# A change to a kernel

A Trainium2 kernel in raw Bass. Each change is traced through the code before it is run; then its result is given, and at the end why.

## The inputs

The reference program's inputs, by name, type and shape:

~~~text
x: float32 [8, 128, 512]
ctx_4096: float32 [8, 128, 512]
mask_BxSxS2_bk0: bool [8, 128, 128]
L0_attn_Wqkv: float32 [512, 384]
L0_attn_bqkv: float32 [384]
L0_attn_Wo: float32 [128, 512]
L0_attn_bo: float32 [512]
L0_xattn_position_bias: float32 [32, 128, 128]
L0_xattn_ln_weight: float32 [512]
L0_xattn_w_q: float32 [4096, 512]
L0_xattn_w_k: float32 [4096, 512]
L0_xattn_w_v: float32 [4096, 512]
L0_xattn_w_out: float32 [512, 4096]
L0_ffn_base_W: float32 [512, 512]
L0_ffn_router_W: float32 [8, 512]
L0_ffn_lora_A: float32 [8, 512, 16]
L0_ffn_lora_B: float32 [8, 16, 512]
~~~

## The kernel

This version passes the check below. Parts that the changes do not touch are left out, as marked.

~~~python
from contextlib import ExitStack
import concourse.bass as bass
from concourse import mybir
ALU = mybir.AluOpType
ACT = mybir.ActivationFunctionType
AX = mybir.AxisListType
F32 = mybir.dt.float32
F32R = mybir.dt.float32r
P = 128
B = 8
C = 512
KC = C // P
T = B * P
HEADS = 32
PAIR = 2
GROUPS = HEADS // PAIR
# ... lines 17 to 26 stand in the diff
SCORE_SCALE = float(P) ** -0.5
LORA_SCALE = 32 / 16
SLOTS = 7
A11_AT, S_C, S_D, A_LAST = slice(0, 1), slice(1, 3), slice(3, 5), slice(5, 7)
PIECE = PAIR * C
QKA, WV, WO, QKB = range(4)
Q_COLS, K_COLS = slice(0, C), slice(C, 2 * C)
# ... lines 34 to 40 left out
def decoder_kernel(nc, x, ctx_t, mask, w_qkv, b_qkv, w_o, b_o, ln_w, pos_bias, weights, w_base, w_routed, w_lora_b,
                   out):
    with ExitStack() as ctx:
        base = [-(-nc.sbuf_base // 64) * 64]
        def region(size):
            at = base[0]
            base[0] += -(-size // 32) * 32
            return at
        def put(name, at, shape, dt=F32):
            return nc.alloc_sbuf_tensor_at(name, shape, dt, offset=at)
# ... lines 51 to 55 left out
        def sem(name):
            return ctx.enter_context(nc.semaphore(name))
        KB = 1024
        acc = sb("acc", [P, B, C])
        ctx_at, x_at = region(56 * KB), region(56 * KB)
# ... lines 61 to 63 left out
        for name, at in (("ctx", ctx_at), ("x", x_at)):
# ... lines 65 to 75 left out
        rows = put("rows", rows_at, [P, B, C])
        xt = [put("xt_hi", x_at, [P, KC, T], F32R), put("xt_lo", x_at + 16 * KB, [P, KC, T], F32R)]
# ... lines 78 to 88 left out
        mask_raw = put("mask_raw", rows_at + 14 * KB, [P, B, P], mask.dtype)
        kt, qt = st
        v = put("v", turn_at, [P, PAIR, B, P])
        wo = [put("wo_hi", w_at + 14 * KB, [P, PAIR, C], F32R), put("wo_lo", w_at + 18 * KB, [P, PAIR, C], F32R)]
        wo_last = [put("wo_last_hi", w_at, [P, PAIR, C], F32R), put("wo_last_lo", w_at + 4 * KB, [P, PAIR, C], F32R)]
        raw_o = raw[1][:, :, :].rearrange("p a n -> p (a n)")
        probs = [put(f"probs{j + 1}", ctx_at + 4 * KB * j, [P, B, P]) for j in range(PAIR)]
        first_probs = [put(f"first_probs{j + 1}", w_at + 14 * KB + 4 * KB * j, [P, B, P]) for j in range(PAIR)]
        probs_t = [put("probs_t1", ctx_at + 8 * KB, [P, 4, B, QUAD]), put("probs_t2", w_at + 22 * KB, [P, 4, B, QUAD])]
        by_block = [t[:, :, :].rearrange("p b n -> p (b n)").rearrange("p (c b q) -> p c b q", c=4, b=B)
# ... lines 99 to 109 stand in the diff
        ident = sb("ident", [P, P])
        earlier = sb("earlier", [P, NE, NE])
        minus_half = sb("minus_half", [P, 2, HALF])
        stats = sb("stats", [P, B, 6])
        mean_var = sb("mean_var", [P, B, 2])
        spread = sb("spread", [P, 2, B])
        rstd = sb("rstd", [P, 2, B])
# ... lines 117 to 125 left out
        logits = sb("logits", [P, B, NE])
        gates = sb("gates", [P, B, NE])
        rank = sb("rank", [P, B, NE])
        top = sb("top", [P, B])
        top_sum = sb("top_sum", [P, B])
        assert base[0] <= nc.sbuf_usable_end
        beats, ties = (probs_t[0][:, n, :, :].rearrange("p b (e j) -> p (b e) j", j=NE) for n in (0, 1))
# ... lines 133 to 151 stand in the diff
        small_loaded = sem("small_loaded")
        b_o_loaded = sem("b_o_loaded")
        ctx_loaded = [sem(f"ctx_loaded{s}") for s in range(4)]
        raw_loaded = [sem(f"raw_loaded{p}") for p in range(2)]
        mask_loaded = sem("mask_loaded")
        bias_loaded = sem("bias_loaded")
        ffn_loaded = sem("ffn_loaded")
# ... lines 159 to 175 left out
        rows_ready = sem("rows_ready")
        rows_ready_v = sem("rows_ready_v")
        rows_t_done = sem("rows_t_done")
        xt_hi_ready = sem("xt_hi_ready")
        xt_lo_ready = sem("xt_lo_ready")
# ... lines 181 to 218 left out
        probs_t1_copied = sem("probs_t1_copied")
# ... lines 220 to 223 left out
        out_added = sem("out_added")
        ffn_hi_ready = sem("ffn_hi_ready")
        ffn_lo_ready = sem("ffn_lo_ready")
        routed_done = sem("routed_done")
# ... lines 228 to 235 stand in the diff
        result_ready = sem("result_ready")
        def half(i):
            return slice(HALF * i, HALF * (i + 1))
        def spans(layer, i):
            return 2 * layer + i + 2
        def cols(i, n=P):
            return slice(n * i, n * (i + 1))
# ... lines 243 to 246 left out
        def _(sp):
            for b in range(HALF):
                sp.dma_start(acc[:, b, :], x[:, b, :]).then_inc(x_loaded[b], 16)
            sp.dma_start(raw_a[:, QKV_COLS], w_qkv).then_inc(raw_qkv_loaded, 16)
            for b in range(HALF, B):
                sp.dma_start(acc[:, b, :], x[:, b, :]).then_inc(x_loaded[b], 16)
# ... lines 253 to 261 left out
            def fetch_out(g):
                for i in range(PAIR):
                    sp.dma_start(raw_o[:, cols(i, C)], weights[g, WO, :, cols(i, C)]).then_inc(raw_loaded[1], 16)
            def fetch_ctx(n, slot, k, j):
                sp.dma_start(tok_raw[OF_CTX][:, slot, :, :],
                             ctx_t[:, 2 * k:2 * k + 2, cols(j, BANK)]).then_inc(ctx_loaded[n], 16)
# ... lines 268 to 302 left out
            sp.wait_ge(rows_t_done, 4 * KC)
# ... lines 304 to 325 left out
            def load_keys(g, j):
                sp.wait_ge(scores_done, 2 * PAIR * (g - 1) + 2 * j + 4)
                sp.dma_start(kt[:, j, :, :].rearrange("p j n -> p (j n)"),
                             keys[g, :, cols(j, T)]).then_inc(k_loaded[j], 16)
# ... lines 330 to 362 left out
            store_blocks(0, 1)
            load_probs_t(0, 1)
            fetch_queries(2)
            next_out(1)
# ... lines 367 to 378 stand in the diff
                load_values(g)
                load_keys(g + 1, 1)
                store_blocks(g, 0)
                load_probs_t(g, 0)
# ... lines 383 to 398 left out
            for b in range(B):
                sp.wait_ge(result_ready, b + 1)
                sp.dma_start(out[:, b, :], acc[:, b, :]).then_inc(stored, 16)
            sp.wait_ge(stored, 16 * B)
        @block.gpsimd
        def _(pool):
# ... lines 405 to 413 left out
            pool.affine_select(out=earlier[:, :, :], in_=earlier[:, :, :], compare_op=ALU.is_gt, fill=0.0, base=0,
                               pattern=[[1, NE], [-1, NE]], channel_multiplier=0).then_inc(consts_ready, 1)
# ... lines 416 to 421 left out
            def root(layer, h, count):
                n = 2 if layer == 1 else 1
                pool.wait_ge(spread_ready, count)
# ... lines 425 to 434 left out
            def sum_weights(p, m, free=None):
# ... lines 436 to 440 left out
                pool.tensor_tensor(s[:, 1, :], a21, a22, ALU.add).then_inc(w_made[p], 1)
                pool.wait_ge(w_made[p], 4 * m + 1)
                pool.tensor_tensor(s[:, 2, :], s[:, 1, :], a11, ALU.subtract).then_inc(w_made[p], 1)
# ... lines 444 to 446 left out
                pool.tensor_tensor(s[:, 3, :], a12, s[:, 2, :], ALU.subtract).then_inc(w_made[p], 1)
                pool.tensor_tensor(s[:, 4, :], a11, a21, ALU.subtract).then_inc(w_made[p], 1)
# ... lines 449 to 453 left out
            def add_mask(g, j):
# ... lines 455 to 457 left out
                pool.tensor_tensor(bias_mask[j][:, :, :], mask_add[:, :, :],
                                   bias[:, j, :].unsqueeze(1).to_broadcast([P, B, P]),
                                   ALU.add).then_inc(bias_mask_ready, 1)
            def low_out(g, to=wo):
                pool.wait_ge(wo_hi_ready, g + 1)
                pool.tensor_tensor(to[1][:, :, :].rearrange("p j n -> p (j n)"), raw_o,
                                   to[0][:, :, :].rearrange("p j n -> p (j n)").bitcast(F32),
                                   ALU.subtract).then_inc(wo_lo_ready, 1)
# ... lines 466 to 468 left out
            pool.wait_ge(xt_hi_ready, KC + 1)
            sum_weights(0, 0)
            pool.wait_ge(w_o_hi_ready, 1)
            pool.tensor_tensor(wq[1][:, OUT_COLS], raw_a[:, OUT_COLS], wq[0][:, OUT_COLS].bitcast(F32),
                               ALU.subtract).then_inc(w_o_lo_ready, 1)
# ... lines 474 to 489 left out
            def normalise_probs(g, j, last=False, of=probs):
                for i in range(2):
# ... lines 492 to 495 left out
                    elif not isinstance(s, int) or s:
                        pool.wait_ge(blocks_turned, 2 * s - 1 + i)
                    pool.tensor_tensor(weighed[i][:, :, :], of[j][:, half(i), :],
                                       row_scale[:, j, half(i)].unsqueeze(2).to_broadcast([P, HALF, P]),
                                       ALU.mult).then_inc(probs_ready, 1)
            add_mask(1, 0)
            normalise_probs(0, 0, of=first_probs)
            sum_for_queries(1)
            normalise_probs(0, 1, of=first_probs)
            add_mask(1, 1)
# ... lines 506 to 512 stand in the diff
                if not last:
                    sum_for_queries(g + 1)
                if then is not None:
                    then()
                normalise_probs(g, 0, last)
                if last:
                    low_out(g, wo_last)
                normalise_probs(g, 1, last)
                if not last:
# ... lines 522 to 530 left out
            root(2, slice(2, HALF), 7)
            root(2, half(1), 8)
        @block.tensor
        def _(pe):
            def three_pass(out_ap, pairs, start=True, stop=True, again=False):
                n = len(pairs) * 3
                k = 0
                for lhs, rhs in pairs:
                    for a, b in ((0, 0), (0, 1), (1, 0)):
                        ins = pe.matmul(out_ap, lhs[a], rhs[b], start=start and k == 0, stop=stop and k == n - 1,
# ... lines 541 to 571 stand in the diff
                    ins.then_inc(rows_t_done, 1)
            def turn_first_rows():
                for k in range(2):
                    pe.wait_ge(rows_ready, k + 1)
                    for c in range(KC):
                        for b in (2 * k, 2 * k + 1):
                            ins = pe.transpose(ROWS_T[0][c][:, cols(b)], rows[:, b, cols(c)], ident[:, :])
                        if k == 1:
                            ins.then_inc(rows_t_done, 1)
            def follow_rows(out_ap, lhs, i):
                for c in range(KC):
                    pe.wait_ge(xt_lo_ready, KC * i + c + 1)
# ... lines 584 to 611 left out
            def weigh_values(s, values_of, turned_probs, halves=(0, 1)):
                for i in halves:
                    pe.wait_ge((probs_t0_copied, probs_t1_copied)[i], s + 1)
# ... lines 615 to 621 left out
            def own_out(i):
                pe.wait_ge(ot_lo_ready, i + 1)
                pe.wait_ge(w_o_lo_ready, 1)
                for b in range(HALF * i, HALF * (i + 1)):
                    if i:
                        pe.wait_ge(out_added, b - HALF + 1)
                    elif b == len(SC):
                        pe.wait_ge(values_copied, 2)
                    three_pass(OWN_OUT[b][:, :], [([s[:, cols(b)] for s in ot0], w_o_s)]).then_inc(out_done, 1)
            def project(n, p, m, of, slots=range(SLOTS), odd=False, same=False, follow=None):
                y, other = (QK[1], QK[0]) if odd else (QK[0], QK[1])
                for s in slots:
# ... lines 634 to 648 left out
                    three_pass(to[:, :],
                               [([h[:, s, cols(k)] for h in w[p]], [h[:, s, k, :] for h in tok[of]])
                                for k in range(2)], start=s in (0, 1, 5), again=True).then_inc(product_done, 1)
            def project_ctx(n, slots=range(SLOTS), **kw):
                project(n, n % 2, n // 2, OF_CTX, slots, odd=n % 2 == 1, **kw)
            def head_scores(g, j, banks=SC):
                s = PAIR * g + j + 1
                if j == 0 and (not isinstance(g, int) or g):
                    pe.wait_ge(out_added, B * g - 2)
# ... lines 658 to 662 left out
            def weigh_head_values(g, j, halves=(0, 1), last=False):
                s = PAIR * g + j + 1
                banks = VO if last and j else TO
                pe.wait_ge(v_loaded, 64 * g + 64)
                if not last:
                    pe.wait_ge(probs_t_loaded[j], 64 * g + 64)
                if banks is TO:
                    pe.wait_ge(ot_lo_ready, 2 * s)
                if j == 0:
                    pe.wait_ge(out_added, B * g + HALF)
                for i in halves:
                    if last:
                        pe.wait_ge((probs_t0_copied, probs_t1_copied)[i], 1 + j + 1)
                    if banks is VO:
                        pe.wait_ge(out_added, B * g + 6 + i + 1)
                    for t in range(HALF):
                        b = HALF * i + t
                        ins = pe.matmul(banks[i][:, cols(t)], v[:, j, b, :], probs_t[j][:, :, b, :], start=True, stop=True)
                    ins.then_inc(pv_done, 1)
            def turn_last_probs(j):
                for i in range(2):
                    pe.wait_ge(probs_ready, 2 * (HEADS - 1 + j) + i + 1)
                    if j:
                        pe.wait_ge((probs_t0_copied, probs_t1_copied)[i], 2)
# ... lines 687 to 689 left out
            def project_out(g, some=range(B)):
                pe.wait_ge(wo_lo_ready, g + 1)
                for b in some:
                    if b == 0:
                        pe.wait_ge(ot_lo_ready, 2 + 2 * PAIR * g + 3)
                        pe.wait_ge(out_added, B * (g + 1))
# ... lines 696 to 699 left out
                    elif b >= 6:
                        pe.wait_ge(out_added, B * (g + 1) + b - 5)
# ... lines 702 to 710 left out
            pe.wait_ge(xt_lo_ready, 2 * KC)
# ... lines 712 to 773 left out
            pair(GROUPS - 1, last=True)
            def last_out():
                g = GROUPS - 1
                def part(b, j):
                    return three_pass(LAST_OUT[b][:, :], [([s[:, j, cols(b)] for s in ot], [s[:, j, :] for s in wo_last])],
# ... lines 779 to 794 stand in the diff
                    part(b, 0)
# ... lines 796 to 847 stand in the diff
                for c in range(KC):
                    act.wait_ge(rows_t_done, 2 * KC * layer + KC * i + c + 1)
                    act.activation(xt[0][:, c, cols(i, BANK)], ROWS_T[layer][c][:, :], ACT.Copy,
                                   scale=1.0).then_inc(xt_hi_ready, 1)
            def take_rows(i):
                for c in range(KC):
                    act.wait_ge(rows_t_done, 2 * KC + KC * i + c + 1)
                    slot = ((0, 5), (6, 3))[i][c // 2]
                    act.activation(tok_raw[OF_X][:, slot, c % 2, :], ROWS_T[1][c][:, :], ACT.Copy,
                                   scale=ln_w_cols[:, c:c + 1]).then_inc(x_rows_copied, 1)
            def normalise(layer, i, some, last=True, ready=None):
                act.wait_ge(rstd_ready, ready or spans(layer, i))
                for b in some:
                    scale = rstd_rms[:, b:b + 1] if layer == 1 else rstd[:, 0, b:b + 1]
                    ins = act.activation(rows[:, b, :], acc[:, b, :], ACT.Identity, scale=scale, bias=shift[:, b:b + 1])
                if last:
                    ins.then_inc(rows_ready, 1)
# ... lines 865 to 871 left out
            def copy_probs_t(s, to):
                act.wait_ge(probs_turned, 2 * s + 1)
                act.copy(to[:, half(0), :], tiles(TO[0])).then_inc(probs_t0_copied, 1)
            def split_out(s, to, halves=(0, 1), banks=TO):
                for i in halves:
                    act.wait_ge(pv_done, 2 * s + i + 1)
                    act.copy(to(i), banks[i][:, :]).then_inc(ot_hi_ready, 1)
            def split_head_out(g, j, banks=TO):
                split_out(PAIR * g + j + 1, lambda i: ot[0][:, j, cols(i, BANK)], banks=banks)
# ... lines 881 to 888 left out
            def ctx_high(slot):
# ... lines 890 to 894 left out
                act.copy(tok[OF_CTX][0][:, slot, :, :], tok_raw[OF_CTX][:, slot, :, :]).then_inc(ctx_hi_ready, 1)
            def x_high(slot):
# ... lines 897 to 900 left out
                act.copy(tok[OF_X][0][:, slot, :, :], tok_raw[OF_X][:, slot, :, :]).then_inc(x_hi_ready, 1)
            def high(p, m, part, free=None):
# ... lines 903 to 908 left out
                at = (A11_AT, S_C, S_D, A_LAST)[part]
                of = (raw[p][:, 0:1, :], w_sum[p][:, S_C, :], w_sum[p][:, S_D, :], last_raw[p])[part]
                act.copy(w[p][0][:, at, :], of).then_inc(w_hi_ready[p], 1)
            def take(n, which, to, odd=False):
# ... lines 913 to 916 left out
                act.copy(to[:, i, j, :], (y, other, y, y)[which][:, :]).then_inc(act_took, 1)
            act.wait_ge(raw_qkv_loaded, 16)
            for part in range(3):
                act.copy(w_qkv_s[0][:, :, cols(part)], raw_qkv_s[:, :, cols(part)]).then_inc(w_qkv_hi_ready, 1)
# ... lines 921 to 925 left out
            act.copy(wq[0][:, OUT_COLS], raw_a[:, OUT_COLS]).then_inc(w_o_hi_ready, 1)
# ... lines 927 to 930 left out
            act.wait_ge(rows_t_done, 2 * KC)
# ... lines 932 to 1012 left out
            def high_out(g, to=wo):
                act.wait_ge(raw_loaded[1], 32 * (GROUPS + g + 1))
                act.copy(to[0][:, :, :].rearrange("p j n -> p (j n)"), raw_o).then_inc(wo_hi_ready, 1)
# ... lines 1016 to 1031 left out
            def pair(g, then=None, first=False, last=False):
# ... lines 1033 to 1049 left out
                for i in range(2):
                    exponentials(PAIR * g + 2, 1, probs[1], i)
                if not last:
                    high_for_queries(g + 1, (2, 3))
                if last:
                    act.wait_ge(product_done, SLOTS * (FIRST + GROUPS))
                    high_out(g, wo_last)
                    copy_last_probs(0)
                else:
                    act.wait_ge(out_done, B * (g + 1))
                    high_out(g)
# ... lines 1061 to 1068 stand in the diff
                act.copy(probs_t[j][:, :, half(0), :].rearrange("p a b q -> p b a q"),
                         QK[0][:, :].rearrange("p (b a q) -> p b a q", b=HALF, a=4)).then_inc(probs_t0_copied, 1)
            pair(1, first=True)
            for g in range(2, 2 + FFN_PARTS):
                pair(g, lambda: high_ffn(g - 2))
            with act.Fori(2 + FFN_PARTS, GROUPS - 1) as g:
                pair(g)
            pair(GROUPS - 1, last=True)
# ... lines 1077 to 1097 stand in the diff
                dve.wait_ge(out_done, B * n + b + 1)
                of = (banks or OUT)[b]
                dve.tensor_tensor(acc[:, b, :], of[:, :], acc[:, b, :], ALU.add).then_inc(out_added, 1)
            def row_stats(layer, b):
                if layer == 0:
                    dve.wait_ge(x_loaded[b], 16)
                else:
                    dve.wait_ge(out_added, (0, 0, B * GROUPS)[layer] + b + 1)
                dve.bn_stats(stats[:, b, :], acc[:, b, :]).then_inc(stats_step, 1)
# ... lines 1107 to 1111 left out
            def spreads(layer, h):
                var = mean_var[:, h, 1]
                dve.wait_ge(stats_step, B * layer + h.stop)
# ... lines 1115 to 1125 left out
            def normalise(h, count, signal=rows_ready):
                dve.wait_ge(rstd_ready, count)
                for b in range(h.start, h.stop):
                    ins = dve.tensor_scalar(rows[:, b, :], acc[:, b, :], mean_var[:, b, 0:1], rstd[:, 0, b:b + 1],
                                            ALU.subtract, ALU.mult)
                ins.then_inc(signal, 1)
            def add_normalised(i):
                h = half(i)
                dve.wait_ge(rstd_ready, spans(1, i))
                dve.tensor_scalar(gain[:, h], rstd[:, 0, h], 1.0, None, ALU.add)
                dve.tensor_tensor(offset[:, h], neg_mean[:, h], rstd[:, 0, h], ALU.mult).then_inc(norm_step, 1)
                dve.wait_ge(norm_step, i + 1)
                dve.wait_ge(rows_ready, spans(1, i))
# ... lines 1139 to 1142 left out
            def split_rows(layer, i, chunks=range(KC)):
                of_layer = {0: 0, 2: 1}[layer]
                for c in chunks:
                    dve.wait_ge(xt_hi_ready, 2 * KC * of_layer + KC * i + c + 1)
                    of, hi = ROWS_T[layer][c][:, :], xt[0][:, c, cols(i, BANK)].bitcast(F32)
                    dve.tensor_tensor(xt[1][:, c, cols(i, BANK)], of, hi, ALU.subtract).then_inc(xt_lo_ready, 1)
            def take_scores(g, j, i, banks=SC, to=probs):
# ... lines 1150 to 1155 left out
                dve.tensor_tensor(to[j][:, half(i), :], tiles(banks[i]), bias_mask[j][:, half(i), :],
                                  ALU.add).then_inc(scores_biased, 1)
# ... lines 1158 to 1161 left out
            def own_probs(i):
# ... lines 1163 to 1165 left out
                dve.tensor_tensor(probs0[:, half(i), :], probs0[:, half(i), :],
                                  inv[:, 0, half(i)].unsqueeze(2).to_broadcast([P, HALF, P]),
                                  ALU.mult).then_inc(probs_ready, 1)
            def row_scales(g, j, i):
# ... lines 1170 to 1173 left out
                dve.tensor_tensor(row_scale[:, j, half(i)], inv[:, j, half(i)], has_key[:, half(i)],
                                  ALU.mult).then_inc(scale_ready, 1)
            def copy_probs_t(s, to):
                dve.wait_ge(probs_turned, 2 * s + 2)
                dve.tensor_copy(to[:, half(1), :], tiles(TO[1])).then_inc(probs_t1_copied, 1)
# ... lines 1179 to 1183 left out
            def copy_last_probs(j):
                dve.wait_ge(probs_turned, 2 + 2 * j + 2)
                dve.tensor_copy(probs_t[j][:, :, half(1), :].rearrange("p a b q -> p b a q"),
                                QK[1][:, :].rearrange("p (b a q) -> p b a q", b=HALF, a=4)).then_inc(probs_t1_copied, 1)
            def split_out(s, hi, lo, halves=(0, 1), banks=TO):
                for i in halves:
                    dve.wait_ge(ot_hi_ready, 2 * s + i + 1)
                    dve.tensor_tensor(lo(i), banks[i][:, :], hi(i).bitcast(F32), ALU.subtract).then_inc(ot_lo_ready, 1)
            def split_own_out(i):
                split_out(0, lambda i: ot0[0][:, cols(i, BANK)], lambda i: ot0[1][:, cols(i, BANK)], (i,))
            def split_head_out(g, j, halves=(0, 1), banks=TO):
                split_out(PAIR * g + j + 1, lambda i: ot[0][:, j, cols(i, BANK)], lambda i: ot[1][:, j, cols(i, BANK)],
                          halves, banks)
            def low(p, m, part):
                at = (A11_AT, S_C, S_D, A_LAST)[part]
# ... lines 1199 to 1202 left out
                dve.tensor_tensor(w[p][1][:, at, :], of, w[p][0][:, at, :].bitcast(F32),
                                  ALU.subtract).then_inc(w_lo_ready[p], 1)
# ... lines 1205 to 1329 left out
            def x_sum(*which):
                t = tok_raw[OF_X]
                dve.wait_ge(x_rows_copied, 2 * KC)
                for i in which:
# ... lines 1334 to 1336 left out
                    dve.tensor_tensor(t[:, to, :, :], t[:, a, :, :], t[:, b, :, :], ALU.subtract).then_inc(x_made, 1)
            def x_lows(*some):
                for slot in some:
                    dve.wait_ge(x_hi_ready, HIGH_X.index(slot) + 1)
                    dve.tensor_tensor(tok[OF_X][1][:, slot, :, :], tok_raw[OF_X][:, slot, :, :],
                                      tok[OF_X][0][:, slot, :, :].bitcast(F32), ALU.subtract).then_inc(x_lo_ready, 1)
# ... lines 1343 to 1345 left out
            def masks(i):
                if i == 0:
                    dve.wait_ge(mask_loaded, 16)
                    dve.tensor_scalar(mask_add[:, :, :], mask_raw[:, :, :], -1.0, -MASKED, ALU.add,
                                      ALU.mult).then_inc(mask_ready, 1)
# ... lines 1351 to 1444 left out
                add_out(g, 7)
            pair(1, first=True)
            with dve.Fori(2, GROUPS - 1) as g:
                pair(g)
# ... lines 1449 to 1487 stand in the diff
                ins.then_inc(route_step, 1)
# ... lines 1489 to 1498 stand in the diff
                                  ALU.subtract).then_inc(logits_ready, 1)
                dve.wait_ge(gates_exp, i + 1)
                flat = gates[:, h, :].rearrange("p t e -> p (t e)")
                others = gates[:, h, :].unsqueeze(2).to_broadcast([P, HALF, NE, NE])
                own = flat.unsqueeze(2).to_broadcast([P, HALF * NE, NE]).rearrange("p (t e) j -> p t e j", e=NE)
                beats4 = beats[:, :, :].rearrange("p (t e) j -> p t e j", e=NE)
                ties4 = ties[:, :, :].rearrange("p (t e) j -> p t e j", e=NE)
                before = earlier[:, :, :].unsqueeze(1).to_broadcast([P, HALF, NE, NE])
                chained(dve.tensor_tensor(beats4, others, own, ALU.is_gt))
                chained(dve.tensor_tensor(ties4, others, own, ALU.is_equal))
                chained(dve.tensor_tensor(ties4, ties4, before, ALU.mult))
                chained(dve.tensor_tensor(beats[:, :, :], beats[:, :, :], ties[:, :, :], ALU.add))
                chained(dve.tensor_reduce(rank[:, h, :].rearrange("p t e -> p (t e)"), beats[:, :, :], AX.X, ALU.add))
                chained(dve.scalar_tensor_tensor(out=logits[:, h, :], in0=rank[:, h, :], scalar=1.5,
                                                 in1=gates[:, h, :], op0=ALU.is_lt, op1=ALU.mult))
                chained(dve.tensor_reduce(top_sum[:, h], logits[:, h, :], AX.X, ALU.add))
                chained(dve.reciprocal(top[:, h], top_sum[:, h]))
# ... lines 1516 to 1544 stand in the diff
    import numpy as np
    import concourse.bacc as bacc
    from concourse.bass_utils import run_bass_kernel_spmd
    def chunked(a):
# ... lines 1549 to 1558 left out
    routed = np.zeros((C, ROUTED), f)
# ... lines 1560 to 1586 left out
~~~

## The check

Each version is built for the chip and then run in the instruction-level simulator with its race detector on. The run must end, and the outputs must be finite and agree with the reference within bounds. A version can fail by a data race, a semaphore race, a deadlock, NaN or inf, wrong values, a read of memory that it has not written, or a refusal by the build. The simulator fills memory that was never written with NaN and refuses most reads of bytes that still belong to an earlier tile.

## Change 1, to the kernel above

~~~diff
--- before.py
+++ after.py
@@ -17,10 +17,13 @@
 HALF = B // 2
 BANK = 512
 QUAD = 32
-FFN_PARTS = 4
 NE, NR = 8, 16
 ROUTED = NE * NR + NE
-ROUTED_AT = 256
+WIDE = NE + C
+FFN_AT = (0, 2 * WIDE, 4 * WIDE, 4 * WIDE + KC * NE * NR + C)
+FFN_PARTS = 3
+NEAR = 256
+NEAR_BASE, FAR = slice(0, NEAR - NE), slice(NEAR - NE, C)
 QKV_COLS, OUT_COLS = slice(0, KC * 3 * P), slice(KC * 3 * P, KC * 3 * P + C)
 EPS = 1e-5
 MASKED = -1e30
@@ -99,11 +102,12 @@
                     for t in probs]
         weighed = [put("weighed0", w_at + 26 * KB, [P, HALF, P]), put("weighed1", rows_at + 14 * KB, [P, HALF, P])]
         ot = [put("ot_hi", ctx_at + 12 * KB, [P, PAIR, T], F32R), put("ot_lo", ctx_at + 20 * KB, [P, PAIR, T], F32R)]
-        ffn_cols = KC * C + KC * ROUTED + C
+        ffn_cols = FFN_AT[-1]
         ffn = [put("ffn_hi", ctx_at + 28 * KB, [P, ffn_cols], F32R),
                put("ffn_lo", ctx_at + 42 * KB, [P, ffn_cols], F32R)]
         ffn_raw = put("ffn_raw", ctx_at + 42 * KB, [P, ffn_cols])
-        mid = probs[0]
+        wide_gates = probs[0]
+        mid_raw = put("mid_raw", ctx_at + 20 * KB, [P, T])
         b_qkv_cols = sb("b_qkv_cols", [P, 3])
         ln_w_cols = sb("ln_w_cols", [P, KC])
         has_key = sb("has_key", [P, B])
@@ -133,19 +137,20 @@
         raw_qkv_s = raw_a[:, QKV_COLS].rearrange("p (c n) -> p c n", c=KC)
         w_qkv_s = [t[:, QKV_COLS].rearrange("p (c n) -> p c n", c=KC) for t in wq]
         w_o_s = [t[:, OUT_COLS] for t in wq]
-        base_s = [t[:, 0:KC * C].rearrange("p (c n) -> p c n", c=KC) for t in ffn]
-        routed_s = [t[:, KC * C:KC * (C + ROUTED)].rearrange("p (c n) -> p c n", c=KC) for t in ffn]
-        lora_b_s = [t[:, KC * (C + ROUTED):ffn_cols] for t in ffn]
+        base_s = [t[:, 0:KC * WIDE].rearrange("p (c n) -> p c n", c=KC) for t in ffn]
+        lora_a_s = [t[:, KC * WIDE:KC * (WIDE + NE * NR)].rearrange("p (c n) -> p c n", c=KC) for t in ffn]
+        lora_b_s = [t[:, ffn_cols - C:ffn_cols] for t in ffn]
         keys = nc.dram_tensor("keys", [GROUPS, P, PAIR * T], F32).ap()
         values = nc.dram_tensor("values", [GROUPS, QUAD, PAIR * B, 4, 4, QUAD], F32).ap()
         by_blocks = nc.dram_tensor("by_blocks", [PAIR, 4, QUAD, 4, B * QUAD], F32).ap()
         bank = [ctx.enter_context(nc.psum_tensor(f"bank{i}", [P, BANK], F32)) for i in range(8)]
         QK, SC, TO, VO = bank[0:2], bank[2:4], bank[4:6], bank[6:8]
-        ROWS_T = (SC + TO, SC + TO, QK + TO)
+        ROWS_T = (SC + TO, SC + TO)
+        LAST_ROWS_T = (QK, VO, SC, SC)
         OWN_OUT = (SC + VO) * 2
         OUT = VO + TO + SC + VO
         LAST_OUT = (SC + QK + TO) + SC
-        BASE = SC + QK
+        FAR_OUT = QK + VO
         x_loaded = [sem(f"x_loaded{b}") for b in range(B)]
         raw_qkv_loaded = sem("raw_qkv_loaded")
         raw_o_loaded = sem("raw_o_loaded")
@@ -228,8 +233,10 @@
         route_step = sem("route_step")
         logits_ready = sem("logits_ready")
         gates_exp = sem("gates_exp")
-        mid_ready = sem("mid_ready")
-        mid_turned = sem("mid_turned")
+        gates_wide = sem("gates_wide")
+        gates_turned = sem("gates_turned")
+        mid_done = sem("mid_done")
+        mid_made = sem("mid_made")
         mid_hi_ready = sem("mid_hi_ready")
         mid_lo_ready = sem("mid_lo_ready")
         ffn_done = sem("ffn_done")
@@ -367,12 +374,17 @@
             fetch_bias(2)
             sp.wait_ge(k_stored, 16 * (GROUPS - 2))
             def fetch_ffn(i):
-                quarter, n = ffn_cols // FFN_PARTS, 0
-                for src, width in ((w_base, KC * C), (w_routed, KC * ROUTED), (w_lora_b, C)):
-                    lo, hi = max(n, quarter * i), min(n + width, quarter * (i + 1))
-                    if lo < hi:
-                        sp.dma_start(ffn_raw[:, lo:hi], src[:, lo - n:hi - n]).then_inc(ffn_loaded, 16)
-                    n += width
+                at = ffn_raw[:, FFN_AT[i]:FFN_AT[i + 1]]
+                routed = w_routed.rearrange("p (c n) -> p c n", c=KC)
+                if i < 2:
+                    wide = at.rearrange("p (c n) -> p c n", c=2)
+                    sp.dma_start(wide[:, :, NE:WIDE], w_base.rearrange("p (c n) -> p c n", c=KC)[:, 2 * i:2 * i + 2, :]
+                                 ).then_inc(ffn_loaded, 16)
+                    sp.dma_start(wide[:, :, 0:NE], routed[:, 2 * i:2 * i + 2, NE * NR:ROUTED]).then_inc(ffn_loaded, 16)
+                else:
+                    sp.dma_start(at[:, 0:KC * NE * NR].rearrange("p (c n) -> p c n", c=KC),
+                                 routed[:, :, 0:NE * NR]).then_inc(ffn_loaded, 16)
+                    sp.dma_start(at[:, KC * NE * NR:], w_lora_b).then_inc(ffn_loaded, 16)
             def refill(g, ffn_part=None, ahead=2):
                 load_keys(g + 1, 0)
                 sp.wait_ge(pv_done, 2 * PAIR * g + 2)
@@ -506,7 +518,7 @@
             low_out(0)
             def low_ffn(i):
                 pool.wait_ge(ffn_hi_ready, i + 1)
-                at = cols(i, ffn_cols // FFN_PARTS)
+                at = slice(FFN_AT[i], FFN_AT[i + 1])
                 pool.tensor_tensor(ffn[1][:, at], ffn_raw[:, at], ffn[0][:, at].bitcast(F32),
                                    ALU.subtract).then_inc(ffn_lo_ready, 1)
             def pair(g, then=None, last=False):
@@ -541,31 +553,18 @@
                                         skip_group_check=again)
                         k += 1
                 return ins
-            def turn_last_rows():
-                for k in range(2):
-                    pe.wait_ge(rows_ready, 6 + k)
-                    pe.wait_ge(rows_ready_v, 2 + k)
-                    for c in range(KC):
-                        if k == 0 and c in (0, 2):
-                            pe.wait_ge(out_added, B * GROUPS + 4 + c)
-                        for b in (2 * k, 2 * k + 1):
-                            ins = pe.transpose(ROWS_T[2][c][:, cols(b)], rows[:, b, cols(c)], ident[:, :])
-                        if k == 1:
-                            ins.then_inc(rows_t_done, 1)
             def turn_rows(layer, i):
                 if i == 0 and layer:
                     pe.wait_ge(out_added, B)
-                pe.wait_ge(rows_ready, spans(layer, i) + (layer == 2))
-                if layer == 2:
-                    pe.wait_ge(rows_ready_v, 4)
-                elif layer == 0:
+                pe.wait_ge(rows_ready, spans(layer, i))
+                if layer == 0:
                     pe.wait_ge(rows_ready_v, 1)
                 for c in range(KC):
                     if i:
                         if layer == 1:
                             pe.wait_ge(x_rows_copied, c + 1)
                         else:
-                            pe.wait_ge(xt_lo_ready, (0, 0, 2 * KC)[layer] + c + 1)
+                            pe.wait_ge(xt_lo_ready, c + 1)
                     for t in range(HALF):
                         ins = pe.transpose(ROWS_T[layer][c][:, cols(t)],
                                            rows[:, HALF * i + t, cols(c)], ident[:, :])
@@ -779,16 +778,19 @@
                                       start=(j == 0), stop=(j == 1))
                 turn_last_probs(1)
                 weigh_head_values(g, 0, last=True)
-                weigh_head_values(g, 1, last=True)
+                weigh_head_values(g, 1, (0,), last=True)
                 pe.wait_ge(wo_lo_ready, GROUPS)
                 pe.wait_ge(out_added, B * g + 6)
                 pe.wait_ge(scores_biased, 2 * HEADS + 2)
                 pe.wait_ge(ot_lo_ready, 2 * HEADS - 1)
                 for b in range(HALF):
+                    if b == 3:
+                        pe.wait_ge(probs_t1_copied, 1 + PAIR)
                     part(b, 0)
                 pe.wait_ge(ot_lo_ready, 2 * HEADS + 1)
                 for b in range(HALF):
                     part(b, 1).then_inc(out_done, 1)
+                weigh_head_values(g, 1, (1,), last=True)
                 for b in range(HALF, B):
                     if b >= 6:
                         pe.wait_ge(out_added, B * GROUPS + b - 6 + 1)
@@ -796,52 +798,89 @@
                 pe.wait_ge(ot_lo_ready, 2 * HEADS + 2)
                 for b in range(HALF, B):
                     part(b, 1).then_inc(out_done, 1)
-            last_out()
-            def routed(i):
-                for pair_of in range(2):
+                    if b == 5:
+                        turn_last_rows(0)
+            def turn_last_rows(p):
+                if p < 2:
+                    pe.wait_ge(rows_ready_v, 2 + p)
+                pe.wait_ge(rows_ready, (6, 7, 8, 8)[p])
+                if p == 0:
+                    pe.wait_ge(out_added, B * GROUPS + HALF)
+                elif p == 2:
+                    pe.wait_ge(mid_made, 1)
+                elif p == 3:
+                    pe.wait_ge(xt_lo_ready, 2 * KC + 2 * p)
+                for m in range(2):
+                    for c in (2 * m, 2 * m + 1):
+                        for b in (2 * p, 2 * p + 1):
+                            ins = pe.transpose(LAST_ROWS_T[p][m][:, cols(2 * (c % 2) + b % 2)], rows[:, b, cols(c)],
+                                               ident[:, :])
+                    ins.then_inc(rows_t_done, 1)
+            def near_bank(t, at=slice(0, NEAR)):
+                return TO[t // 2][:, NEAR * (t % 2) + at.start:NEAR * (t % 2) + at.stop]
+            def near(i, some):
+                for t in some:
+                    b = HALF * i + t
+                    if i:
+                        pe.wait_ge(result_ready, 2 * (t // 2) + 2)
+                    else:
+                        pe.wait_ge(out_added, B * GROUPS + HALF + t // 2 + 1)
                     for c in range(KC):
-                        if pair_of == 0:
-                            pe.wait_ge(xt_lo_ready, 2 * KC + KC * i + c + 1)
-                        for n in range(2):
-                            ins = three_pass(VO[n][:, slice(ROUTED_AT * pair_of, ROUTED_AT * pair_of + ROUTED)],
-                                             [([s[:, c, cols(HALF * i + 2 * pair_of + n)] for s in xt],
-                                               [s[:, c, :] for s in routed_s])], start=(c == 0), stop=(c == KC - 1))
+                        pe.wait_ge(xt_lo_ready, 2 * KC + 2 * (b // 2) + c // 2 + 1)
+                        ins = three_pass(near_bank(t), [([s[:, c, cols(b)] for s in xt],
+                                                         [s[:, c, 0:NEAR] for s in base_s])],
+                                         start=(c == 0), stop=(c == KC - 1))
+                if some[-1] == HALF - 1:
                     ins.then_inc(routed_done, 1)
-            def base_out(i, some):
+            def far(i, some):
                 for t in some:
                     b = HALF * i + t
                     if i:
                         pe.wait_ge(result_ready, t + 1)
-                    elif t >= len(SC):
-                        pe.wait_ge(xt_lo_ready, 2 * KC * 2)
-                    three_pass(BASE[t][:, :],
-                               [([s[:, c, cols(b)] for s in xt], [s[:, c, :] for s in base_s])
-                                for c in range(KC)], stop=False)
-            def turn_mids(i):
-                pe.wait_ge(mid_ready, i + 1)
+                    three_pass(FAR_OUT[t][:, 0:FAR.stop - FAR.start],
+                               [([s[:, c, cols(b)] for s in xt], [s[:, c, NEAR:WIDE] for s in base_s])
+                                for c in range(KC)])
+            def mids(i):
+                if i == 0:
+                    pe.wait_ge(out_added, B * GROUPS + 7)
+                three_pass(SC[0][:, :], [([s[:, c, :] for s in lora_a_s], [s[:, c, cols(i, BANK)] for s in xt])
+                                         for c in range(KC)]).then_inc(mid_done, 1)
+            def turn_gates(i):
+                if i == 0:
+                    pe.wait_ge(out_added, B * (GROUPS + 1))
+                pe.wait_ge(gates_wide, i + 1)
                 for t in range(HALF):
-                    ins = pe.transpose(TO[i][:, cols(t)], mid[:, HALF * i + t, :], ident[:, :])
-                ins.then_inc(mid_turned, 1)
-            def lora(i):
+                    ins = pe.transpose(SC[1][:, cols(t)], wide_gates[:, HALF * i + t, :], ident[:, :])
+                ins.then_inc(gates_turned, 1)
+            def lora(i, some):
                 pe.wait_ge(mid_lo_ready, i + 1)
-                for t in range(HALF):
+                for t in some:
                     b = HALF * i + t
-                    three_pass(BASE[t][:, :], [([s[:, 0, cols(b)] for s in ot], lora_b_s)],
-                               start=False).then_inc(ffn_done, 1)
-            turn_last_rows()
+                    three_pass(near_bank(t, slice(NE, NEAR)),
+                               [([s[:, 0, cols(b)] for s in ot], [s[:, NEAR_BASE] for s in lora_b_s])],
+                               start=False, again=True)
+                    three_pass(FAR_OUT[t][:, 0:FAR.stop - FAR.start],
+                               [([s[:, 0, cols(b)] for s in ot], [s[:, FAR] for s in lora_b_s])],
+                               start=False, again=True).then_inc(ffn_done, 1)
+            last_out()
             pe.wait_ge(ffn_lo_ready, FFN_PARTS)
-            routed(0)
-            pe.wait_ge(out_added, B * (GROUPS + 1))
-            base_out(0, (0,))
-            turn_rows(2, 1)
-            base_out(0, (1, 2, 3))
-            turn_mids(0)
-            routed(1)
-            lora(0)
-            base_out(1, (0, 1, 2))
-            turn_mids(1)
-            base_out(1, (3,))
-            lora(1)
+            near(0, (0,))
+            turn_last_rows(1)
+            near(0, (1, 2, 3))
+            mids(0)
+            far(0, (0, 1))
+            turn_gates(0)
+            far(0, (2, 3))
+            turn_last_rows(2)
+            lora(0, (0, 1, 2))
+            turn_last_rows(3)
+            lora(0, (3,))
+            near(1, (0, 1, 2, 3))
+            mids(1)
+            far(1, (0, 1))
+            turn_gates(1)
+            far(1, (2, 3))
+            lora(1, (0, 1, 2, 3))
         @block.scalar
         def _(act):
             def split_rows(layer, i):
@@ -1061,8 +1100,8 @@
                 if then is not None:
                     then()
             def high_ffn(i):
-                act.wait_ge(ffn_loaded, 16 * (1, 2, 4, 6)[i])
-                at = cols(i, ffn_cols // FFN_PARTS)
+                act.wait_ge(ffn_loaded, 32 * (i + 1))
+                at = slice(FFN_AT[i], FFN_AT[i + 1])
                 act.copy(ffn[0][:, at], ffn_raw[:, at]).then_inc(ffn_hi_ready, 1)
             def copy_last_probs(j):
                 act.wait_ge(probs_turned, 2 + 2 * j + 1)
@@ -1077,21 +1116,29 @@
             copy_last_probs(1)
             split_head_out(GROUPS - 1, 0)
             split_head_out(GROUPS - 1, 1, VO)
-            normalise(2, 0, (0,), ready=6)
-            normalise(2, 0, (2,), ready=7)
-            def split_last_rows(i):
-                for c in range(KC):
-                    act.wait_ge(rows_t_done, 4 * KC + KC * i + c + 1)
-                    act.activation(xt[0][:, c, cols(i, BANK)], ROWS_T[2][c][:, :], ACT.Copy,
+            def split_last_rows(p):
+                for m in range(2):
+                    act.wait_ge(rows_t_done, 4 * KC + 2 * p + m + 1)
+                    act.activation(xt[0][:, 2 * m:2 * m + 2, cols(p, 2 * P)],
+                                   LAST_ROWS_T[p][m][:, :].rearrange("p (c n) -> p c n", c=2), ACT.Copy,
                                    scale=1.0).then_inc(xt_hi_ready, 1)
-            split_last_rows(0)
-            normalise(2, 1, (4, 5), ready=8)
-            split_last_rows(1)
-            for i in range(2):
+            def exp_gates(i):
                 act.wait_ge(logits_ready, i + 1)
                 act.activation(gates[:, half(i), :], logits[:, half(i), :], ACT.Exp).then_inc(gates_exp, 1)
-                act.wait_ge(mid_turned, i + 1)
-                act.copy(ot[0][:, 0, cols(i, BANK)], TO[i][:, :]).then_inc(mid_hi_ready, 1)
+            def high_mid(i):
+                act.wait_ge(mid_made, i + 1)
+                act.copy(ot[0][:, 0, cols(i, BANK)], mid_raw[:, cols(i, BANK)]).then_inc(mid_hi_ready, 1)
+            normalise(2, 0, (0,), ready=6)
+            split_last_rows(0)
+            normalise(2, 0, (2,), ready=7)
+            split_last_rows(1)
+            exp_gates(0)
+            normalise(2, 1, (4, 5, 6, 7), ready=8)
+            high_mid(0)
+            split_last_rows(2)
+            split_last_rows(3)
+            exp_gates(1)
+            high_mid(1)
         @block.vector
         def _(dve):
             def add_out(n, b, banks=None):
@@ -1449,39 +1496,41 @@
             pair(GROUPS - 1, last=True)
             copy_last_probs(1)
             split_head_out(GROUPS - 1, 0)
-            split_head_out(GROUPS - 1, 1, banks=VO)
-            def normalise_last(some, count):
+            split_head_out(GROUPS - 1, 1, (0,), VO)
+            def normalise_last(b, count):
                 dve.wait_ge(rstd_ready, count)
-                for b in some:
-                    ins = dve.tensor_scalar(rows[:, b, :], acc[:, b, :], mean_var[:, b, 0:1], rstd[:, 0, b:b + 1],
-                                            ALU.subtract, ALU.mult)
-                ins.then_inc(rows_ready_v, 1)
+                dve.tensor_scalar(rows[:, b, :], acc[:, b, :], mean_var[:, b, 0:1], rstd[:, 0, b:b + 1],
+                                  ALU.subtract, ALU.mult).then_inc(rows_ready_v, 1)
             def add_last(b):
                 add_out(GROUPS, b, LAST_OUT)
+            def split_last_rows(p):
+                for m in range(2):
+                    dve.wait_ge(xt_hi_ready, 2 * KC + 2 * p + m + 1)
+                    at = (slice(None), slice(2 * m, 2 * m + 2), cols(p, 2 * P))
+                    dve.tensor_tensor(xt[1][at], LAST_ROWS_T[p][m][:, :].rearrange("p (c n) -> p c n", c=2),
+                                      xt[0][at].bitcast(F32), ALU.subtract).then_inc(xt_lo_ready, 1)
             add_last(0)
             row_stats(2, 0)
             add_last(1)
             row_stats(2, 1)
             add_last(2)
             spreads(2, slice(0, 2))
+            split_head_out(GROUPS - 1, 1, (1,), VO)
             row_stats(2, 2)
+            normalise_last(1, 6)
             add_last(3)
-            normalise_last((1,), 6)
             row_stats(2, 3)
             spreads(2, slice(2, HALF))
             add_last(4)
-            normalise_last((3,), 7)
+            split_last_rows(0)
+            normalise_last(3, 7)
             add_last(5)
-            split_rows(2, 0, (0,))
             add_last(6)
-            split_rows(2, 0, (1,))
             add_last(7)
-            split_rows(2, 0, (2, 3))
+            split_last_rows(1)
             for b in range(HALF, B):
                 row_stats(2, b)
             spreads(2, half(1))
-            normalise_last((6, 7), 8)
-            split_rows(2, 1)
             steps = [0]
             def chained(ins):
                 steps[0] += 1
@@ -1489,10 +1538,10 @@
                 dve.wait_ge(route_step, steps[0])
             def route(i):
                 h = half(i)
-                dve.wait_ge(routed_done, 2 * (i + 1))
+                dve.wait_ge(routed_done, i + 1)
                 for n in range(2):
-                    tile_pair = VO[n][:, :].rearrange("p (t n) -> p t n", t=2)[:, :, NE * NR:NE * NR + NE]
-                    ins = dve.tensor_copy(rank[:, h, :].rearrange("p (t n) e -> p n t e", n=2)[:, n], tile_pair)
+                    tile_pair = TO[n][:, :].rearrange("p (t n) -> p t n", t=2)[:, :, 0:NE]
+                    ins = dve.tensor_copy(rank[:, HALF * i + 2 * n:HALF * i + 2 * n + 2, :], tile_pair)
                     chained(ins)
                 chained(dve.tensor_reduce(top[:, h], rank[:, h, :], AX.X, ALU.max))
                 dve.tensor_tensor(logits[:, h, :], rank[:, h, :], top[:, h].unsqueeze(2).to_broadcast([P, HALF, NE]),
@@ -1516,29 +1565,36 @@
                 chained(dve.scalar_tensor_tensor(out=rank[:, h, :], in0=logits[:, h, :], scalar=LORA_SCALE,
                                                  in1=top[:, h].unsqueeze(2).to_broadcast([P, HALF, NE]),
                                                  op0=ALU.mult, op1=ALU.mult))
-                for t in range(HALF):
-                    b = HALF * i + t
-                    at = ROUTED_AT * (t // 2)
-                    mids = VO[t % 2][:, at:at + NE * NR].rearrange("p (e r) -> p e r", e=NE)
-                    ins = dve.tensor_tensor(mid[:, b, :].rearrange("p (e r) -> p e r", e=NE), mids,
-                                            rank[:, b, :].unsqueeze(2).to_broadcast([P, NE, NR]), ALU.mult)
-                ins.then_inc(mid_ready, 1)
-            def split_mid(i):
+                dve.tensor_copy(wide_gates[:, h, :].rearrange("p t (e r) -> p (t e) r", e=NE),
+                                rank[:, h, :].rearrange("p t e -> p (t e)").unsqueeze(2).to_broadcast(
+                                    [P, HALF * NE, NR])).then_inc(gates_wide, 1)
+            def weigh_mid(i):
+                at = cols(i, BANK)
+                dve.wait_ge(mid_done, i + 1)
+                dve.wait_ge(gates_turned, i + 1)
+                dve.tensor_tensor(mid_raw[:, at], SC[0][:, :], SC[1][:, :], ALU.mult).then_inc(mid_made, 1)
                 dve.wait_ge(mid_hi_ready, i + 1)
-                dve.tensor_tensor(ot[1][:, 0, cols(i, BANK)], TO[i][:, :], ot[0][:, 0, cols(i, BANK)].bitcast(F32),
+                dve.tensor_tensor(ot[1][:, 0, at], mid_raw[:, at], ot[0][:, 0, at].bitcast(F32),
                                   ALU.subtract).then_inc(mid_lo_ready, 1)
-            def results(i):
-                for t in range(HALF):
+            def results(i, some):
+                for t in some:
                     b = HALF * i + t
                     dve.wait_ge(ffn_done, b + 1)
-                    dve.tensor_tensor(acc[:, b, :], BASE[t][:, :], acc[:, b, :], ALU.add).then_inc(result_ready, 1)
+                    at = NEAR * (t % 2)
+                    dve.tensor_tensor(acc[:, b, NEAR_BASE], TO[t // 2][:, at + NE:at + NEAR], acc[:, b, NEAR_BASE],
+                                      ALU.add)
+                    dve.tensor_tensor(acc[:, b, FAR], FAR_OUT[t][:, 0:FAR.stop - FAR.start], acc[:, b, FAR],
+                                      ALU.add).then_inc(result_ready, 1)
             dve.wait_ge(consts_ready, 1)
             route(0)
-            split_mid(0)
-            results(0)
+            weigh_mid(0)
+            split_last_rows(2)
+            results(0, (0, 1))
+            split_last_rows(3)
+            results(0, (2, 3))
             route(1)
-            split_mid(1)
-            results(1)
+            weigh_mid(1)
+            results(1, (0, 1, 2, 3))
 def kernel(x, ctx_4096, mask_BxSxS2_bk0, L0_attn_Wqkv, L0_attn_bqkv, L0_attn_Wo, L0_attn_bo,
            L0_xattn_position_bias, L0_xattn_ln_weight, L0_xattn_w_q, L0_xattn_w_k, L0_xattn_w_v, L0_xattn_w_out,
            L0_ffn_base_W, L0_ffn_router_W, L0_ffn_lora_A, L0_ffn_lora_B):
~~~

### Trace

1. The hunks, in order.
 - Constants: WIDE = 520, FFN_AT = (0, 1040, 2080, 3104), FFN_PARTS 3, NEAR 256, FAR = 248:512.
 - Buffers: `ffn_cols`; `mid` becomes `wide_gates` on `probs[0]`; `mid_raw` at ctx_at + 20 KB.
 - Views: `base_s`, `lora_a_s`, `lora_b_s`.
 - Banks: LAST_ROWS_T = (QK, VO, SC, SC), FAR_OUT = QK + VO, near output in TO.
 - Semaphores: `gates_wide`, `gates_turned`, `mid_done`, `mid_made`.
 - SP `fetch_ffn`; Pool `low_ffn`.
 - PE: old layer-2 turns removed, `last_out` reordered, `turn_last_rows`, `near`, `far`, `mids`, `turn_gates`, `lora`.
 - ACT: `high_ffn` and the new tail. DVE: the tail, `route`, `weigh_mid`, `results`.

2. FFN layout. The old `ffn_cols` was 2048 + 544 + 512 = 3104, and the new one is 2080 + 512 + 512 = 3104, so 12416 bytes still fit each 14 KB gap. `lora_a_s` covers 2080:2592 and `lora_b_s` 2592:3104. Parts 0 and 1 each load two chunks of 520 columns: router in 0:8, base in 8:520. Part 2 loads A and B. Each part raises `ffn_loaded` by 32, and `high_ffn` waits for 32, 64, 96, which are the full cumulative counts.

3. `mid_raw` and `ot_lo`. `ot_lo` starts at the same ctx_at + 20 KB, so `mid_raw` is exactly `ot[1][:, 0, :]`. Does DVE overwrite an operand still in use? `weigh_mid(0)` waits for `mid_done` 1, set by a PE matmul after all of `last_out`, so the old reads are over. The final subtract reads and writes the same addresses with the same pattern, after ACT's copy through `mid_hi_ready`.

4. `last_out`. LAST_OUT[3] is QK[1], which held turned probabilities; with the second half of `weigh_head_values` moved later, `pe.wait_ge(probs_t1_copied, 1 + PAIR)` restores that ordering. The first four `part(b, 1)` need `ot_lo_ready` 65, given by DVE's first-half split. DVE then runs adds 0 to 2 on their `out_done`, and splits the second half (66) before PE's parts 4 to 7 need it. No cycle appears.

5. Row turns. `turn_last_rows(0)` needs `rows_ready_v` 2, `rows_ready` 6 and add 3; DVE issues `normalise_last(1, 6)` and `add_last(3)` without needing those turns. `rows_t_done` starts at 16 and gains 2 per p; ACT waits for 16 + 2p + m + 1. `xt_lo_ready` starts at 8 and gains 2 per p; the p = 3 turn waits for 14, the count after p = 2, before reusing SC. The p = 2 turn waits for `mid_made`, after DVE has read SC. These chains advance.

6. Widths. `near` gives 256 columns: 8 router, 248 base. `far` uses weight columns 256:520, which is 264 wide, and FAR is also 264. The result slices agree.

7. New operand in `weigh_mid`: `dve.tensor_tensor(mid_raw[:, at], SC[0][:, :], SC[1][:, :], ALU.mult)`. Both tensor inputs are PSUM banks. The Trainium skill's PSUM page says that a VectorE instruction may take at most one tensor input from PSUM, and that a second one is read as zeros with no error. On that rule the LoRA middle becomes zero. Whether the builder refuses it cannot be settled from the printed lines.

8. Accumulation in `near`. Tile t = 0 uses TO[0] columns 0:256 and t = 1 uses columns 256:512. Each begins with `start=(c == 0)`. The first matmul of t = 1 therefore clears the written bits of the whole 2 KiB bank, including t = 0's finished columns. Its own matmuls set bits only on 256:512. `lora` for t = 0 then runs with `start=False` on columns 8:256, finds clear bits and overwrites in the first pass. The base product for the first 248 output columns of tiles 0 and 2 is lost, and likewise 4 and 6 in the second half. `again=True` only skips a group check; it sets no bits. The PSUM page describes exactly this loss without an error. `far` is clean, with one tile per bank.

9. Who touches TO during `lora`? PE runs tile 0 and increments `ffn_done` to 1, then immediately runs tile 1 into TO[0] columns 264:512. DVE's `results` waits only for `ffn_done` b + 1, then reads TO[0] columns 8:256 for tile 0. Does anything order that read against tile 1's writes? `lora` waits only once, on `mid_lo_ready`; there is no `result_ready` wait between its tiles.
 In the first half DVE does `split_last_rows(2)` before that read, which may delay it but waits on nothing from `lora` tile 1. In the second half `results(1, ...)` follows `weigh_mid(1)` directly: it can read tile 4 at `ffn_done` 5 while PE writes tile 5 into the same bank, on all four quadrants.
 The columns are disjoint, but the Trainium skill states that TensorE and VectorE colliding on one bank and quadrant is an error whatever the addresses. The same happens in TO[1] between t = 2 and t = 3, except that in the first half `turn_last_rows(3)` stands between them.

10. Neighbouring reuse. `near(1)` waits for `result_ready` 2 and 4, so both readers of a bank finish before its next start; that guard is bank-wide, unlike `lora`'s. `far(1)` waits per tile on its own bank. `mids(1)` overwrites SC[0] after the xt_lo waits of `near(1)`, which follow DVE's read of the p = 3 turns. These places close.

11. Weighing. No deadlock was found. Three faults remain: two PSUM operands, lost base sums, and unordered PE writes beside DVE reads in a TO bank. The lost sums would show only in the final comparison. The bank conflict is unordered in the program itself and is met during the run, before outputs are compared. The forecast is a data race through the PSUM bank conflict, with wrong values next if accesses are compared only by column, and a refusal of the two-PSUM operand a smaller possibility.

Verdict before the run: it fails with a data race (chance of passing: 8 in 100).

### Result

The version was refused by the build.

~~~text
AssertionError: tensor_tensor: in0 and in1 cannot both be in PSUM; an instruction reads at most one non-scalar input from PSUM (copy one to SBUF first)
  line 1640, in kernel: decoder_kernel(nc, *args)
  line 1142, in decoder_kernel: @block.vector
  line 1590, in _: weigh_mid(0)
  line 1575, in weigh_mid: dve.tensor_tensor(mid_raw[:, at], SC[0][:, :], SC[1][:, :], ALU.mult).then_inc(mid_made, 1)
~~~

## Trying a fix

Step 7 found it: the message's in0 and in1 are `SC[0]` and `SC[1]` in `weigh_mid(0)`. A repair must bring the gates into SBUF, waiting before the product. Steps 8 and 9 hold too: `near` clears tile sums, and `results` reads a TO bank unguarded.

~~~diff
--- before.py
+++ after.py
@@ -830,5 +830,5 @@
                         ins = three_pass(near_bank(t), [([s[:, c, cols(b)] for s in xt],
                                                          [s[:, c, 0:NEAR] for s in base_s])],
-                                         start=(c == 0), stop=(c == KC - 1))
+                                         start=(c == 0 and t % 2 == 0), stop=(c == KC - 1), again=t % 2 == 1)
                 if some[-1] == HALF - 1:
                     ins.then_inc(routed_done, 1)
@@ -1573,5 +1573,6 @@
                 dve.wait_ge(mid_done, i + 1)
                 dve.wait_ge(gates_turned, i + 1)
-                dve.tensor_tensor(mid_raw[:, at], SC[0][:, :], SC[1][:, :], ALU.mult).then_inc(mid_made, 1)
+                chained(dve.tensor_copy(mid_raw[:, at], SC[1][:, :]))
+                dve.tensor_tensor(mid_raw[:, at], SC[0][:, :], mid_raw[:, at], ALU.mult).then_inc(mid_made, 1)
                 dve.wait_ge(mid_hi_ready, i + 1)
                 dve.tensor_tensor(ot[1][:, 0, at], mid_raw[:, at], ot[0][:, 0, at].bitcast(F32),
@@ -1580,5 +1581,5 @@
                 for t in some:
                     b = HALF * i + t
-                    dve.wait_ge(ffn_done, b + 1)
+                    dve.wait_ge(ffn_done, b + 2 - t % 2)
                     at = NEAR * (t % 2)
                     dve.tensor_tensor(acc[:, b, NEAR_BASE], TO[t // 2][:, at + NE:at + NEAR], acc[:, b, NEAR_BASE],
~~~

The gates reach `mid_raw` first and `chained` orders the product. Only even tiles start a TO bank, so odd ones overwrite cleared columns and both sums survive for `lora`. `results` now waits for both tiles of its bank: 2, 4, 6, 8, and tile 3's `lora` needs only `xt_lo_ready` 14, so no cycle appears. Odd tiles need `again`, as in `project`. Left-out lines and the reordered tail remain the main risk. Chance of passing: 77 in 100.

The patched version passed the check.

The run confirms the patched version as a whole, not on a chip; the `near` and `results` hunks were not tested alone. The patch cures the fault and gives up overlap: an even tile's read, FAR included, waits for the odd tile. "must bring the gates into SBUF": copying `SC[0]` instead would also meet the rule. "clears tile sums": `near` clears bits, and `lora` overwrites. "needs only `xt_lo_ready` 14": also `rows_ready` 8 and `mid_lo_ready` 1. Step 9 holds partly.

## Why change 1 failed

The deciding rule is that a VectorE instruction takes at most one non-scalar input from PSUM; the message states it, and so does the Trainium skill's PSUM page. Before the change the product obeyed it: `mids` came from `VO` in PSUM, but the gate factor was `rank`, an SBUF tensor broadcast over the columns. Turning the gates on PE moved that factor into PSUM too.

On a chip. The build refuses this version, so no program exists and nothing reaches a chip.

The trace in hindsight. Step 7 found the cause and quoted the line, but closed with "Whether the builder refuses it cannot be settled from the printed lines". Step 11 then ranked the refusal last. An operand breaking a stated engine limit is illegal in every schedule and, where the builder checks it as here, is met while the kernel is traced, before any race or value. A refusal of operands that the hardware rules do not allow should have come first.

Step 9 also errs: `turn_last_rows(3)` does not stand between tile 2's read and tile 3's write. DVE reads tile 2 after `split_last_rows(3)`, hence after that turn, and PE writes tile 3 right after it, so the two are unordered there too.

The second faults, in steps 8 and 9, follow from the printed lines, but no run showed them. The patched version mends both together with the refused operand, so its pass does not show what either would have done alone.

To carry over. When a change alters the inputs of a VectorE instruction with two tensor inputs, check which memory each lives in: at most one may be in PSUM. Where the builder checks this, as it does here for `tensor_tensor`, the refusal comes before any race or wrong value that the trace finds.
